# Placement of the last batch's output projections in the software-pipelined low-rank attention loop

A Trainium2 kernel in Tile, reviewed for correctness before it was run.

## The reference

~~~python
import numpy as np
import jax
import jax.numpy as jnp
def _softmax(x, axis=-1):
    return jax.nn.softmax(x, axis=axis)
def _gelu(x):
    return jax.nn.gelu(x, approximate=True)
def _silu(x):
    return jax.nn.silu(x)
def _sigmoid(x):
    return jax.nn.sigmoid(x)
def _layernorm(x, axis=-1, eps=1e-05):
    m = jnp.mean(x, axis=axis, keepdims=True)
    v = jnp.var(x, axis=axis, keepdims=True)
    return (x - m) / jnp.sqrt(v + eps)
def _scatter_add(tgt, idx, src, axis=0):
    return tgt.at[idx].add(src)
def _segment_sum(src, seg, n):
    return jax.ops.segment_sum(src, seg, n)
kernel_name = 'mk_hybrid_d1_jaxref_r8_c8e238'
def setup_inputs(seed: int=0):
    np.random.seed(seed)
    _w = jnp.asarray
    def _L0_attn_a_setup():
        import jax, jax.numpy as jnp
        import numpy as np
        BATCH, SEQ, D_MODEL, N_HEADS, D_HEAD = (2, 256, 256, 16, 128)
        ATTN_SCALE = np.sqrt(D_HEAD).astype(np.float32)
        IGNORE = jnp.float32(-100000.0)
        key = jax.random.key(seed)
        ks = jax.random.split(key, 5)
        init = 1.0 / np.sqrt(D_MODEL)
        return {'x': jax.random.normal(ks[0], (BATCH, SEQ, D_MODEL), jnp.float32), 'W_Q': jax.random.normal(ks[1], (N_HEADS, D_MODEL, D_HEAD), jnp.float32) * init, 'W_K': jax.random.normal(ks[2], (N_HEADS, D_MODEL, D_HEAD), jnp.float32) * init, 'W_V': jax.random.normal(ks[3], (N_HEADS, D_MODEL, D_HEAD), jnp.float32) * init, 'W_O': jax.random.normal(ks[4], (N_HEADS, D_HEAD, D_MODEL), jnp.float32) * init, 'b_Q': jnp.zeros((N_HEADS, D_HEAD), jnp.float32), 'b_K': jnp.zeros((N_HEADS, D_HEAD), jnp.float32), 'b_V': jnp.zeros((N_HEADS, D_HEAD), jnp.float32), 'b_O': jnp.zeros((D_MODEL,), jnp.float32)}
    _L0_attn_a_in = _L0_attn_a_setup()
    def _L0_attn_b_setup():
        import jax, jax.numpy as jnp
        import numpy as np
        EMBED = 256
        HEADS = 16
        NOPE = 128
        VDIM = 128
        ROPE = 64
        Q_HEAD = NOPE + ROPE
        KV_RANK = 64
        BASE = 10000.0
        def _rope(x, offset=0):
            d = x.shape[-1]
            n = x.shape[-2]
            theta = BASE ** (-2.0 * jnp.arange(d // 2, dtype=jnp.float32) / d)
            pos = jnp.arange(n, dtype=jnp.float32) + offset
            ang = pos[:, None] * theta[None, :]
            cos, sin = (jnp.cos(ang), jnp.sin(ang))
            x1 = x[..., 0::2]
            x2 = x[..., 1::2]
            o1 = x1 * cos - x2 * sin
            o2 = x1 * sin + x2 * cos
            return jnp.stack([o1, o2], axis=-1).reshape(x.shape)
        key = jax.random.key(seed)
        ks = jax.random.split(key, 6)
        b, n = (2, 256)
        s = lambda fin: 1.0 / np.sqrt(fin)
        return {'x': jax.random.normal(ks[0], (b, n, EMBED), jnp.float32), 'Wqa': jax.random.normal(ks[1], (EMBED, 64), jnp.float32) * s(EMBED), 'Wqb': jax.random.normal(ks[2], (64, HEADS * Q_HEAD), jnp.float32) * s(64), 'Wkva': jax.random.normal(ks[3], (EMBED, KV_RANK + ROPE), jnp.float32) * s(EMBED), 'Wkvb': jax.random.normal(ks[4], (KV_RANK, HEADS * (NOPE + VDIM)), jnp.float32) * s(KV_RANK), 'Wout': jax.random.normal(ks[5], (HEADS * VDIM, EMBED), jnp.float32) * s(HEADS * VDIM)}
    _L0_attn_b_in = _L0_attn_b_setup()
    def _L0_ffn_setup():
        import jax, jax.numpy as jnp
        import numpy as np
        L, B, D = (256, 1, 256)
        H = 16
        DK, DV = (D // 2, D)
        HDK, HDV = (DK // H, DV // H)
        RATIO = 2
        BASE = 10000.0
        EPS = 1e-05
        def _apply_rotary(x, cos, sin):
            d2 = x.shape[-1] // 2
            x1, x2 = (x[..., :d2], x[..., d2:])
            return jnp.concatenate([x1 * cos - x2 * sin, x2 * cos + x1 * sin], axis=-1)
        key = jax.random.key(seed)
        ks = jax.random.split(key, 8)
        s = 0.02
        return {'x': jax.random.normal(ks[0], (L, B, D), jnp.float32), 'conv_w': jax.random.normal(ks[1], (D, 2), jnp.float32) * 0.5, 'Wq': jax.random.normal(ks[2], (D, DK), jnp.float32) * s, 'Wk': jax.random.normal(ks[3], (D, DK), jnp.float32) * s, 'Wv': jax.random.normal(ks[4], (D, DV), jnp.float32) * s, 'Wg': jax.random.normal(ks[5], (D, DV), jnp.float32) * s, 'router_w': jax.random.normal(ks[6], (H, HDV, RATIO), jnp.float32) * s, 'Wout': jax.random.normal(ks[7], (DV, D), jnp.float32) * s}
    _L0_ffn_in = _L0_ffn_setup()
    _d = {'L0_attn_a_x': _L0_attn_a_in['x'], 'L0_attn_a_W_Q': _L0_attn_a_in['W_Q'], 'L0_attn_a_W_K': _L0_attn_a_in['W_K'], 'L0_attn_a_W_V': _L0_attn_a_in['W_V'], 'L0_attn_a_W_O': _L0_attn_a_in['W_O'], 'L0_attn_a_b_Q': _L0_attn_a_in['b_Q'], 'L0_attn_a_b_K': _L0_attn_a_in['b_K'], 'L0_attn_a_b_V': _L0_attn_a_in['b_V'], 'L0_attn_a_b_O': _L0_attn_a_in['b_O'], 'L0_attn_b_Wqa': _L0_attn_b_in['Wqa'], 'L0_attn_b_Wqb': _L0_attn_b_in['Wqb'], 'L0_attn_b_Wkva': _L0_attn_b_in['Wkva'], 'L0_attn_b_Wkvb': _L0_attn_b_in['Wkvb'], 'L0_attn_b_Wout': _L0_attn_b_in['Wout'], 'L0_ffn_conv_w': _L0_ffn_in['conv_w'], 'L0_ffn_Wq': _L0_ffn_in['Wq'], 'L0_ffn_Wk': _L0_ffn_in['Wk'], 'L0_ffn_Wv': _L0_ffn_in['Wv'], 'L0_ffn_Wg': _L0_ffn_in['Wg'], 'L0_ffn_router_w': _L0_ffn_in['router_w'], 'L0_ffn_Wout': _L0_ffn_in['Wout']}
    _x0 = _d['L0_attn_a_x']
    _d['L0_attn_a_x'] = jax.random.normal(jax.random.fold_in(jax.random.key(seed), 1), (4, 512, 256), dtype=_x0.dtype)
    del _x0
    return _d
def reference(L0_attn_a_x, L0_attn_a_W_Q, L0_attn_a_W_K, L0_attn_a_W_V, L0_attn_a_W_O, L0_attn_a_b_Q, L0_attn_a_b_K, L0_attn_a_b_V, L0_attn_a_b_O, L0_attn_b_Wqa, L0_attn_b_Wqb, L0_attn_b_Wkva, L0_attn_b_Wkvb, L0_attn_b_Wout, L0_ffn_conv_w, L0_ffn_Wq, L0_ffn_Wk, L0_ffn_Wv, L0_ffn_Wg, L0_ffn_router_w, L0_ffn_Wout):
    def _L0_attn_a_ref(x, W_Q, W_K, W_V, W_O, b_Q, b_K, b_V, b_O):
        import jax, jax.numpy as jnp
        import numpy as np
        BATCH, SEQ, D_MODEL, N_HEADS, D_HEAD = (2, 256, 256, 16, 128)
        ATTN_SCALE = np.sqrt(D_HEAD).astype(np.float32)
        IGNORE = jnp.float32(-100000.0)
        q = jnp.einsum('bpd,hde->bphe', x, W_Q) + b_Q
        k = jnp.einsum('bpd,hde->bphe', x, W_K) + b_K
        v = jnp.einsum('bpd,hde->bphe', x, W_V) + b_V
        scores = jnp.einsum('bqhe,bkhe->bhqk', q, k) / ATTN_SCALE
        S = x.shape[1]
        causal = jnp.tril(jnp.ones((S, S), bool))
        scores = jnp.where(causal, scores, IGNORE)
        attn = jax.nn.softmax(scores, axis=-1)
        z = jnp.einsum('bkhe,bhqk->bqhe', v, attn)
        out = jnp.einsum('bqhe,hed->bqd', z, W_O) + b_O
        return out
    def _L0_attn_b_ref(x, Wqa, Wqb, Wkva, Wkvb, Wout):
        import jax, jax.numpy as jnp
        import numpy as np
        EMBED = 256
        HEADS = 16
        NOPE = 128
        VDIM = 128
        ROPE = 64
        Q_HEAD = NOPE + ROPE
        KV_RANK = 64
        BASE = 10000.0
        def _rope(x, offset=0):
            d = x.shape[-1]
            n = x.shape[-2]
            theta = BASE ** (-2.0 * jnp.arange(d // 2, dtype=jnp.float32) / d)
            pos = jnp.arange(n, dtype=jnp.float32) + offset
            ang = pos[:, None] * theta[None, :]
            cos, sin = (jnp.cos(ang), jnp.sin(ang))
            x1 = x[..., 0::2]
            x2 = x[..., 1::2]
            o1 = x1 * cos - x2 * sin
            o2 = x1 * sin + x2 * cos
            return jnp.stack([o1, o2], axis=-1).reshape(x.shape)
        b, n, _ = x.shape
        q = x @ Wqa @ Wqb
        q = q.reshape(b, n, HEADS, Q_HEAD).transpose(0, 2, 1, 3)
        q_nope, q_pe = (q[..., :NOPE], q[..., NOPE:])
        ckv = x @ Wkva
        compressed, k_pe = (ckv[..., :KV_RANK], ckv[..., KV_RANK:])
        k_pe = jnp.broadcast_to(k_pe[:, None], (b, HEADS, n, ROPE))
        kv = compressed @ Wkvb
        kv = kv.reshape(b, n, HEADS, NOPE + VDIM).transpose(0, 2, 1, 3)
        k_nope, v = (kv[..., :NOPE], kv[..., NOPE:])
        q_pe = _rope(q_pe)
        k_pe = _rope(k_pe)
        qf = jnp.concatenate([q_nope, q_pe], axis=-1)
        kf = jnp.concatenate([k_nope, k_pe], axis=-1)
        scale = 1.0 / np.sqrt(Q_HEAD)
        scores = jnp.einsum('bhnd,bhmd->bhnm', qf, kf) * scale
        causal = jnp.tril(jnp.ones((n, n), dtype=bool))
        scores = jnp.where(causal, scores, jnp.finfo(scores.dtype).min)
        attn = jax.nn.softmax(scores, axis=-1)
        out = jnp.einsum('bhnm,bhmd->bhnd', attn, v)
        out = out.transpose(0, 2, 1, 3).reshape(b, n, HEADS * VDIM)
        return out @ Wout
    def _L0_ffn_ref(x, conv_w, Wq, Wk, Wv, Wg, router_w, Wout):
        import jax, jax.numpy as jnp
        import numpy as np
        L, B, D = (256, 1, 256)
        H = 16
        DK, DV = (D // 2, D)
        HDK, HDV = (DK // H, DV // H)
        RATIO = 2
        BASE = 10000.0
        EPS = 1e-05
        def _apply_rotary(x, cos, sin):
            d2 = x.shape[-1] // 2
            x1, x2 = (x[..., :d2], x[..., d2:])
            return jnp.concatenate([x1 * cos - x2 * sin, x2 * cos + x1 * sin], axis=-1)
        x = jnp.transpose(x, (1, 0, 2))
        b, l, d = x.shape
        x_prev = jnp.pad(x, ((0, 0), (1, 0), (0, 0)))[:, :l]
        x = jax.nn.silu(x_prev * conv_w[:, 0] + x * conv_w[:, 1])
        q = jax.nn.silu(x @ Wq)
        k = x @ Wk
        v = x @ Wv
        g = x @ Wg
        q = q.reshape(b, l, H, HDK).transpose(0, 2, 1, 3)
        k = k.reshape(b, l, H, HDK).transpose(0, 2, 1, 3)
        v = v.reshape(b, l, H, HDV).transpose(0, 2, 1, 3)
        inv_freq = 1.0 / BASE ** (jnp.arange(0, HDK, 2, dtype=jnp.float32) / HDK)
        freqs = jnp.arange(l, dtype=jnp.float32)[:, None] * inv_freq[None, :]
        cos, sin = (jnp.cos(freqs), jnp.sin(freqs))
        q = _apply_rotary(q, cos, sin)
        k = _apply_rotary(k, cos, sin)
        logits = jnp.einsum('bhld,hdr->bhlr', v, router_w)
        scores = jax.nn.softmax(logits, axis=-1)
        onehot = jax.nn.one_hot(jnp.argmax(scores, axis=-1), RATIO, dtype=scores.dtype)
        masked_scores = scores * onehot
        masked_ind = onehot
        sum_ind = jnp.cumsum(masked_ind, axis=2)
        norm = jnp.where(sum_ind > 0, 1.0 / jnp.maximum(sum_ind, 1.0), 0.0)[..., None]
        q_exp = q[:, :, :, None, :] * masked_scores[..., None] * norm
        k_exp = k[:, :, :, None, :] * masked_ind[..., None]
        q_exp = q_exp.reshape(b, H, l, RATIO * HDK)
        k_exp = k_exp.reshape(b, H, l, RATIO * HDK)
        qk = jnp.einsum('bhld,bhmd->bhlm', q_exp, k_exp) * HDK ** (-0.5)
        mask = jnp.tril(jnp.ones((l, l), dtype=qk.dtype))
        qk = qk * mask
        o = jnp.einsum('bhlm,bhmd->bhld', qk, v)
        o = o.transpose(0, 2, 1, 3)
        mu = jnp.mean(o, axis=-1, keepdims=True)
        var = jnp.var(o, axis=-1, keepdims=True)
        o = (o - mu) / jnp.sqrt(var + EPS)
        out = jax.nn.silu(g) * o.reshape(b, l, d)
        out = out @ Wout
        return jnp.transpose(out, (1, 0, 2))
    x = L0_attn_a_x
    x = x + _L0_attn_a_ref(_layernorm(x, axis=-1), L0_attn_a_W_Q, L0_attn_a_W_K, L0_attn_a_W_V, L0_attn_a_W_O, L0_attn_a_b_Q, L0_attn_a_b_K, L0_attn_a_b_V, L0_attn_a_b_O)
    x = x + _L0_ffn_ref(_layernorm(x, axis=-1), L0_ffn_conv_w, L0_ffn_Wq, L0_ffn_Wk, L0_ffn_Wv, L0_ffn_Wg, L0_ffn_router_w, L0_ffn_Wout)
    x = x + _L0_attn_b_ref(_layernorm(x, axis=-1), L0_attn_b_Wqa, L0_attn_b_Wqb, L0_attn_b_Wkva, L0_attn_b_Wkvb, L0_attn_b_Wout)
    x = x + _L0_ffn_ref(_layernorm(x, axis=-1), L0_ffn_conv_w, L0_ffn_Wq, L0_ffn_Wk, L0_ffn_Wv, L0_ffn_Wg, L0_ffn_router_w, L0_ffn_Wout)
    return x
_drawn_inputs = setup_inputs
def setup_inputs(seed=0):
    import zlib
    import numpy as np
    out = dict(_drawn_inputs(seed))
    spreads = {'L0_attn_a_b_Q': (0.0, 0.1),
     'L0_attn_a_b_K': (0.0, 0.8),
     'L0_attn_a_b_V': (0.0, 0.1),
     'L0_attn_a_b_O': (0.0, 0.1)}
    factors = {'L0_ffn_conv_w': 8.0,
     'L0_ffn_Wq': 8.0,
     'L0_ffn_Wk': 8.0,
     'L0_ffn_Wv': 8.0,
     'L0_ffn_Wg': 8.0,
     'L0_ffn_router_w': 8.0,
     'L0_ffn_Wout': 8.0}
    for name, (base, spread) in spreads.items():
        noise = np.random.default_rng([zlib.crc32(name.encode()), seed]).standard_normal(out[name].shape)
        drawn = base * np.exp(spread * noise) if base else spread * noise
        out[name] = jnp.asarray(drawn.astype(out[name].dtype))
    for name, factor in factors.items():
        out[name] = (out[name] * factor).astype(out[name].dtype)
    return out
~~~

## The kernel before

This version read memory that it had not written, or went out of bounds:

~~~text
RuntimeError: Attempt to read data for sbuf tensor zTb_10380 (id: 1508) accessed memory that's potentially conflicting with
  - zTb_9382 (line 65, id: 1383)
~~~

Parts that the change does not touch are left out, as marked.

~~~python
import itertools
import math
from contextlib import ExitStack
import numpy as np
import concourse.bass as bass
import concourse.tile as tile
from concourse import mybir
from concourse._compat import with_exitstack
from concourse.masks import make_causal_mask, make_identity
F32 = mybir.dt.float32
I32 = mybir.dt.int32
AF = mybir.ActivationFunctionType
ALU = mybir.AluOpType
AX = mybir.AxisListType
PSUM = bass.MemoryType.PSUM
DRAM = bass.MemoryType.DRAM
P = 128
B, S, D = 4, 512, 256
NT = S // P
DC = D // P
H = 16
DH = 128
RANK = 64
NOPE, ROPE, VDIM = 128, 64, 128
QHEAD = NOPE + ROPE
HDK, HDV = 8, 16
DK, DV = 128, 256
NIN = 2 * DK + 2 * DV + H
EPS = 1e-5
MASK = -1e30
@with_exitstack
def network(ctx: ExitStack, tc: tile.TileContext, ins: dict, out: bass.AP):
    nc = tc.nc
    const = ctx.enter_context(tc.tile_pool(name="const", bufs=1))
    xpool = ctx.enter_context(tc.tile_pool(name="x", bufs=1))
    xtpool = ctx.enter_context(tc.tile_pool(name="xT", bufs=4))
    lnpool = ctx.enter_context(tc.tile_pool(name="ln", bufs=2))
    gpool = ctx.enter_context(tc.tile_pool(name="g", bufs=1))
    wpool = ctx.enter_context(tc.tile_pool(name="w", bufs=1))
    small = ctx.enter_context(tc.tile_pool(name="small", bufs=4))
    bounce = ctx.enter_context(tc.tile_pool(name="bounce", bufs=2, space=DRAM))
    dram = ctx.enter_context(tc.tile_pool(name="dram", bufs=1, space=DRAM))
    psum = ctx.enter_context(tc.tile_pool(name="psum", bufs=1, space=PSUM))
    def ps_sc():
        return psum.tile([P, 512], F32, tag="sc", name="ps_sc", bufs=3)
    def ps_tp():
        return psum.tile([P, 512], F32, tag="tp", name="ps_tp", bufs=2)
    def ps_mm():
        return psum.tile([P, 512], F32, tag="mm", name="ps_mm", bufs=2)
    def ps_pz():
        return psum.tile([P, 512], F32, tag="pz", name="ps_pz")
    ctx.enter_context(tc.manual_schedule())
    x = [
        [xpool.tile([P, D], F32, tag=f"x{b}_{t}", name=f"x{b}_{t}") for t in range(NT)]
# ... lines 55 to 63 left out
    def slot(tag, name, cols=None):
        return wpool.tile([P, slots[tag]], F32, tag=tag, name=name)[:, : cols or slots[tag]]
# ... lines 66 to 69 left out
    ident = const.tile([P, P], F32, name="ident")
    make_identity(nc, ident)
    causal = const.tile([P, P], F32, name="causal")
    make_causal_mask(nc, causal, MASK)
    minus_half = const.tile([P, 8], F32, name="minus_half")
    nc.gpsimd.memset(minus_half, -0.5)
    def new_xT():
        return xtpool.tile([P, DC, S], F32, tag="xT", name="xT")
# ... lines 78 to 98 left out
    def norm(b, take, extra=None, tiles=range(NT), xT=None):
        stats = lnpool.tile([P, NT, 6], F32, name="stats")
        mv = lnpool.tile([P, NT, 2], F32, name="mv")
# ... lines 102 to 105 left out
        rstd = lnpool.tile([P, NT], F32, name="rstd")
        shift = lnpool.tile([P, NT], F32, name="shift")
# ... lines 108 to 115 left out
        def normalise(t):
            xn = lnpool.tile([P, D], F32, name="xn")
# ... lines 118 to 136 left out
    Q = 32
    NQ = P // Q
    NB = NT * (NT + 1) // 2
    first_block = [k * NT - k * (k - 1) // 2 for k in range(NT)]
    def attention_full(events, prologue, prologue_end):
        HG = 4
# ... lines 143 to 161 left out
        bias = wpool.tile([P, 3, H], F32, name="bias")
# ... lines 163 to 172 left out
        bq = wpool.tile([P, H], F32, name="bq")
# ... lines 174 to 219 left out
        def score(u, t):
            if t == 0:
                pr = slot(f"probs{u % 2}", "probs").rearrange("p (t k) -> p t k", t=NT)
                nmax = small.tile([P, 4], F32, tag="nmax", name="nmax")
                total = small.tile([P, 4], F32, tag="total", name="total")
# ... lines 225 to 246 left out
        def divide(u):
            pr, _, total = probs[u]
            inv = small.tile([P, 4], F32, tag="inv", name="inv")
# ... lines 250 to 263 left out
        def carry(u):
            flat = slot(f"turned{u % 2}", "probsT")
            turned[u] = flat.rearrange("p (j n b) -> p j n b", j=NQ, b=Q)
            way = bounce.tile([P, NQ * NB * Q], F32, tag="way", name="way")
# ... lines 268 to 369 left out
    w_in = const.tile([P, DC, NIN], F32, name="w_in")
    w_out = const.tile([P, DC, D], F32, name="w_out")
    conv = const.tile([P, DC, 2], F32, name="conv")
    rot = const.tile([P, 2, B - 1, HDK // 2], F32, name="rot")
    HT = NT // 2
    gslots = dict(w0=HT * DV, w1=HT * DV, cx=DC * HT * P, q=HT * DK, gd=HT * (DV + H))
    gslots.update({f"kv{l}": HT * (DK + DV) for l in range(B)})
    def wide(tag, half, name=None, cols=None):
        tile_ = gpool.tile([P, gslots[tag]], F32, tag=f"{tag}_{half}", name=name or tag)
        return tile_[:, : cols or gslots[tag]]
    def gated_weights():
# ... lines 381 to 388 left out
        rw = gpool.tile([P, DC, 2], F32, name="rw")
        nc.sync.dma_start(rw, ins["f_router"])
        yield
        per_head = gpool.tile([P, DC, H], F32, name="per_head")
# ... lines 393 to 401 left out
        diff = gpool.tile([P, DC], F32, name="diff")
# ... lines 403 to 427 left out
        mean = gpool.tile([P, DC, H], F32, name="mean")
# ... lines 429 to 437 left out
    def gated(layer, l, xT, xT_before, tiles, half, after):
# ... lines 439 to 444 left out
        def little(name, cols, tag=None):
            return gpool.tile([P, HT * H], F32, tag=f"{tag or name}_{half}", name=name)[:, :cols]
# ... lines 447 to 521 left out
        e = gpool.tile([P, B, HT * H], F32, tag=f"e_{half}", name="e")[:, :, : nt * H]
# ... lines 523 to 549 left out
        a = gpool.tile([P, B, HT * H], F32, tag=f"a_{half}", name="a")[:, :, : nt * H]
# ... lines 551 to 640 left out
    OCT = H // 8
    lower, upper = slice(0, RANK), slice(RANK, P)
    tables = dram.tile([P, 3 * S], F32, name="tables")
    to_queries = dram.tile([P, OCT * S], F32, name="to_queries")
    to_output = [dram.tile([P, 4 * D], F32, name=f"to_output{o}") for o in range(OCT)]
    def lowrank_weights():
# ... lines 647 to 659 left out
        wout = []
        places = [("kv1", 1), ("kv2", 0), ("kv2", 1), ("kv3", 0), ("kv3", 1), ("q", 0)]
        for i, place in enumerate(places):
            h0, h1 = 3 * i, min(H, 3 * i + 3)
            part = wide(*place, "wout", (h1 - h0) * D).rearrange("p (h d) -> p h d", d=D)
# ... lines 665 to 728 left out
    def attention_lowrank(xTs, events):
# ... lines 730 to 775 left out
            for i in range(3):
                nc.gpsimd.memset(lw["probs"][t][i][:, t * P + (i + 1) * 32 :], 0.0)
        def rotated(first, second, ps):
            rank, straight = (p.rearrange("p (i q) -> p i q", q=32) for p in ps)
            t1, t2 = (
                slot(tag, "turns", S).rearrange("p (i q) -> p i q", q=32)
                for tag in ("wq0", lw["turn"])
            )
            nc.vector.tensor_tensor(t1, straight, lw["cos"], ALU.mult)
            nc.vector.tensor_tensor(t2, straight, lw["sin"], ALU.mult)
            nc.scalar.copy(first[lower], rank[lower])
            nc.scalar.copy(second[upper], rank[upper])
            def rest():
                nc.vector.stream_shuffle(t2, t2, partner)
                nc.gpsimd.tensor_tensor(second[lower], t1[lower], t2[lower], ALU.add)
                nc.gpsimd.tensor_tensor(first[upper], t1[upper], t2[upper], ALU.add)
            return rest
        def compress_queries(b):
            qas[b] = slot("wk0", "qa")
            ps = ps_mm()
            for c in range(DC):
                nc.tensor.matmul(
                    ps,
                    lhsT=lw["wqa"][:, c].rearrange("p i r -> p (i r)"),
                    rhs=xTs[b][:, c, :],
                    start=(c == 0),
                    stop=(c == DC - 1),
                )
            nc.scalar.activation(qas[b], ps, AF.Copy, scale=scale)
        def compress_keys(b):
            pk = [ps_mm() for _ in range(2)]
            for i in range(2):
                for c in range(DC):
                    nc.tensor.matmul(
                        pk[i],
                        lhsT=lw["wkv"][:, c, i].rearrange("p i r -> p (i r)"),
                        rhs=xTs[b][:, c, :],
                        start=(c == 0),
                        stop=(c == DC - 1),
                    )
            keys[b] = [slot(f"{tag}{b % 2}", f"kTb{s}") for s, tag in enumerate(("qT", "kT"))]
            rotated(*(k.rearrange("p (i q) -> p i q", q=32) for k in keys[b]), pk)()
        def compress_values(b):
            vals[b] = rests[b % 2].rearrange("p (t r) -> p t r", t=NT)
            pc = ps_mm()
            for t in range(NT):
                for c in range(DC):
                    nc.tensor.matmul(
                        pc[:, t * RANK : (t + 1) * RANK],
                        lhsT=xTs[b][:, c, t * P : (t + 1) * P],
                        rhs=lw["wkv"][:, c, 0, 0, :],
                        start=(c == 0),
                        stop=(c == DC - 1),
                    )
            nc.vector.tensor_copy(vals[b], pc[:, : NT * RANK].rearrange("p (t r) -> p t r", r=RANK))
        def project(b, o, p):
            if p == 0:
                queries[b, o] = [
                    slot(tag, f"qTb{s}").rearrange("p (i h q) -> p i h q", h=4, q=32)
                    for s, tag in enumerate((("queries", "probs0")[o % 2], f"v{o % 2}"))
                ]
            pq = [ps_mm() for _ in range(2)]
            for ps, half in zip(pq, (lower, upper)):
                nc.tensor.matmul(
                    ps,
                    lhsT=lw["wq"][half, o, p].rearrange("r s k -> r (s k)"),
                    rhs=qas[b][half, :],
                    start=True,
                    stop=True,
                )
            q = queries[b, o]
            return rotated(q[0][:, :, p, :], q[1][:, :, p, :], pq)
        sums, rests = {}, {}
        def score(u, i):
            b, o, s, t = units[u]
            q, kT, probs = queries[b, o][s], keys[b][s], lw["probs"][t]
            if i == 0:
                nmax = small.tile([P, 4], F32, tag="nmax", name="nmax")
                total = small.tile([P, 4], F32, tag="total", name="total")
                sums[u] = nmax, total
            nmax, total = sums[u]
            m = t * P + (i + 1) * 32
            ps = ps_sc()[:, :m]
            nc.tensor.matmul(
                ps,
                lhsT=q[:, m // 32 - 1].rearrange("p h q -> p (h q)"),
                rhs=kT[:, :m],
                start=True,
                stop=True,
            )
            nc.vector.tensor_tensor_reduce(
                ps, ps, lw["mask"][:, S - m :], -1.0, 3.0e38, ALU.add, ALU.min, nmax[:, i : i + 1]
            )
            nc.scalar.activation(
                probs[i][:, :m],
                ps,
                AF.Exp,
                bias=nmax[:, i : i + 1],
                scale=-1.0,
                accum_out=total[:, i : i + 1],
            )
        def divide(u):
            t = units[u][3]
            probs = lw["probs"][t]
            inv = small.tile([P, 4], F32, tag="inv", name="inv")
            nc.vector.reciprocal(inv, sums.pop(u)[1])
            for i in range(4):
                m = t * P + (i + 1) * 32
                nc.gpsimd.tensor_scalar(
                    probs[i][:, :m], probs[i][:, :m], inv[:, i : i + 1], 1.0, ALU.mult, ALU.mult
                )
        def turn(u, k):
            t = units[u][3]
            pt = ps_tp()
            for i in range(4):
                nc.tensor.transpose(
                    pt.rearrange("p (h i q) -> p h i q", h=4, i=4)[:, :, i, :],
                    lw["probs"][t][i][:, k * P : (k + 1) * P],
                    ident,
                )
            to = lw["probsT"][k][:, t % 2, :]
            if k == 1 and t > 1:
                nc.vector.tensor_copy(to, pt)
            else:
                nc.scalar.copy(to, pt)
        quads, turns = {}, itertools.count()
        open_bank = []
        def values(u, k):
            b, o, s, t = units[u]
            if k == 0:
                open_bank.append(ps_pz())
            pz = open_bank[-1]
            first = 0 if k < t else 1
            for i in range(2):
                nc.tensor.matmul(
                    pz[i * RANK : (i + 1) * RANK, first * 256 :],
                    lhsT=vals[b][:, k, :],
                    rhs=lw["probsT"][k][:, first:, i * 256 : (i + 1) * 256],
                    start=(k == 0),
                    stop=(k == t),
                )
            if k == t:
                if s == 0:
                    quads[b, o, t // 2] = slot(f"zT{1 + next(turns) % 3}", "zTb").rearrange(
                        "p (s n) -> p s n", s=2
                    )
                nc.vector.tensor_copy(quads[b, o, t // 2][:, s, :], open_bank.pop())
        def output(b, o, t):
            po = ps_mm()
            for i in range(4):
                nc.tensor.matmul(
                    po[:, :D],
                    lhsT=quads[b, o, t // 2][:, i // 2, t % 2 * D + i % 2 * P :][:, :P],
                    rhs=lw["wvo"][o][:, i, :],
                    start=(i == 0),
                    stop=(i == 3),
                )
            nc.vector.tensor_tensor(x[b][t], x[b][t], po[:, :D], ALU.add)
        def prologue(i):
            stage = i - H * B
            if i == H * (B - 1):
                load_first()
            elif stage == -4:
                load_queries()
            elif stage == -3:
                load_angles()
                compress_queries(0)
            elif stage == -2:
                lw["turn"] = "probs_2"
                project(0, 0, 0)()
            elif stage == -1:
                load_keys()
                project(0, 0, 2)()
            elif stage == 0:
                project(0, 0, 3)()
                buffers()
                probs_of(0, [split(f"squares{k}", k) for k in range(2)])
                probs_of(3, [slot("probs1", "probs3")])
        def prologue_end(i):
            stage = i - H * B
            if stage == -2:
                project(0, 0, 1)()
            elif stage == -1:
                compress_keys(0)
        plan = [[[] for _ in range(4)] for _ in range(n + 3)]
        def at(u, i, what, *args):
            plan[u][i].append((what, args))
        def project_at(u, i, *pair):
            at(u, i, lambda: later.append(project(*pair)))
        for q, (b, o) in enumerate(octets):
            u = 8 * q
            if q + 1 < len(octets):
                places = ((0, 1), (1, 2), (2, 1), (3, 0)) if q + 2 == len(octets) else ((1, 0), (3, 1), (5, 0), (6, 1))
                for p, (j, i) in enumerate(places):
                    project_at(u + j, i, *octets[q + 1], p)
            if b + 1 < B:
                places = (9, 1), (9, 3), (11, 0), (11, 3)
            elif o == 0:
                places = (7, 1), (7, 3), (15, 1), (15, 3)
            else:
                places = (2, 2), (2, 3), (10, 0), (10, 1)
            for t, (j, i) in enumerate(places):
                at(u + j, i, output, b, o, t)
            if o == 0 and b + 1 < B:
                for what, j in ((compress_queries, 7), (compress_keys, 10), (compress_values, 11)):
                    at(u + j, 3, what, b + 1)
        beside_at = ((1, 1, 0, 1), (1, 1, 1, 1), (1, 2, 1, 1), (1, 2, 2, 2))
        later = []
        def loop(former):
            for u in range(n + 3):
                b, jb = divmod(u, per_batch)
                if u in (1, 2):
                    former(n + u)
                    if u == 1:
                        lw["turn"] = "wk1"
                        probs_of(1, [slot("zT0", "probs1")])
                        probs_of(2, [slot("probs_2", "probs2")])
                        rests.update(enumerate(split(f"turned{k}", 2 + k) for k in range(2)))
                        compress_values(0)
                    else:
                        load_last()
                events(u, b, jb)
                for i in range(4):
                    ks = [i] if b < B - 1 else [2 * i, 2 * i + 1]
                    for k in ks:
                        if u > 2 and k <= units[u - 3][3] and units[u - 3][3] % 2:
                            values(u - 3, k)
                    if b < B - 1:
                        score(u, i)
                    for k in ks:
                        if 1 < u < n + 2 and k <= units[u - 2][3]:
                            turn(u - 2, k)
                    if B - 1 == b:
                        score(u, i)
                    if i == 0 and 0 < u <= n:
                        divide(u - 1)
                    if later:
                        later.pop()()
                    for what, args in plan[u][i]:
                        what(*args)
                    beside(beside_at[units[u][3]][i] if b < B - 1 else 3 if jb > 7 else 2)
        return prologue, prologue_end, loop
    HALVES = [range(HT), range(HT, NT)]
    gated_in = [{}, {}]
    lowrank_in = {}
    complete = set()
    def keep_lowrank(b):
        def take(xT):
            lowrank_in[b] = xT
        return take
    def finished(layer, l):
        complete.add((layer, l))
        if layer == 0 and l > 1:
            norms.add(norm(l, keep_lowrank(l)))
        return
        yield
    def then_gated(layer, l, after=None):
        def take(xT):
            gated_in[layer][l] = xT
            halves = [
                gated(layer, l, xT, gated_in[layer].get(l - 1), HALVES[half], half, after)
                for half in range(2)
            ]
            work.add(in_turn(*halves), finished(layer, l))
        return take
    def last_half(xT):
        gated_in[1][B - 1] = xT
        work.add(gated(1, B - 1, xT, gated_in[1][B - 2], HALVES[0], 0, store))
    def last_quarters(xT):
        jobs = [gated(1, B - 1, xT, gated_in[1][B - 2], [t], t % 2, store) for t in HALVES[1]]
        work.add(in_turn(*jobs))
    def during_full(i, b, h):
        if (b, h) == (0, 1):
            work.add(gated_weights(), lowrank_weights())
        if b and b < B and h == 6:
            norms.add(norm(b - 1, then_gated(0, b - 1)))
        if (b, h) == (B - 1, 0):
            assert (0, 0) in complete
            norms.add(norm(0, keep_lowrank(0)))
    def during_lowrank(u, b, jb):
        if u == 0:
            assert (0, 1) in complete
            norms.add(norm(1, keep_lowrank(1)))
        if u == 3:
            norms.add(norm(B - 1, then_gated(0, B - 1)))
        if (b, jb) == (B - 1, 11):
            norms.add(norm(B - 1, last_half, tiles=HALVES[0]))
        if 0 < b < B and jb == 4:
            norms.add(norm(b - 1, then_gated(1, b - 1, store)))
    def store(b, t):
        nc.sync.dma_start(out[b, t * P : (t + 1) * P, :], x[b][t])
    prologue, prologue_end, loop = attention_lowrank(lowrank_in, during_lowrank)
    loop(attention_full(during_full, prologue, prologue_end))
    while norms.jobs:
        beside()
    norms.add(norm(B - 1, last_quarters, tiles=HALVES[1], xT=gated_in[1][B - 1]))
    while norms.jobs or work.jobs:
        beside()
def _constants():
    f = np.float32
    j = np.arange(ROPE // 2, dtype=f)
    theta = f(10000.0) ** (f(-2.0) * j / f(ROPE))
    ang = (np.arange(S, dtype=f)[None, :] * theta[:, None].astype(f)).astype(f)
    c, s = np.cos(ang).astype(f), np.sin(ang).astype(f)
    cos = np.concatenate([np.ones((RANK, S), f), c, c])
    sin = np.concatenate([np.zeros((RANK, S), f), -s, s])
    inv = f(1.0) / f(10000.0) ** (np.arange(0, HDK, 2, dtype=f) / f(HDK))
    ang = (np.arange(1, B, dtype=f)[:, None] * inv[None, :].astype(f)).astype(f)
    rot = np.stack([np.cos(ang), np.sin(ang)]).astype(f)
    return {"c_cos": cos, "c_sin": sin, "c_rot": rot}
def _layout(inp):
    def rows(w):
        return w.reshape(-1, P, w.shape[-1]).transpose(1, 0, 2)
    def a(name):
        return np.asarray(inp[name])
    def heads(w):
        return w.transpose(1, 0, 2).reshape(D, H * DH)
    wqb = a("L0_attn_b_Wqb").reshape(RANK, H, QHEAD)
    wkvb = a("L0_attn_b_Wkvb").reshape(RANK, H, NOPE + VDIM)
    wkva = a("L0_attn_b_Wkva")
    pe = wkva[:, RANK:]
    even, odd = np.arange(0, ROPE, 2), np.arange(1, ROPE, 2)
    straight, swapped = np.concatenate([even, odd]), np.concatenate([odd, even])
    qpe = wqb[:, :, NOPE:]
    wv = a("L0_ffn_Wv")
    laid = {
        "x": a("L0_attn_a_x"),
        "a_wq": rows(heads(a("L0_attn_a_W_Q"))),
        "a_wk": rows(heads(a("L0_attn_a_W_K"))),
        "a_wv": rows(heads(a("L0_attn_a_W_V"))),
        "a_wo": a("L0_attn_a_W_O").transpose(1, 0, 2),
        "a_b": np.stack([a("L0_attn_a_b_Q").T, a("L0_attn_a_b_K").T, a("L0_attn_a_b_V").T], axis=1),
        "a_bo": a("L0_attn_a_b_O"),
        "b_wqa": rows(a("L0_attn_b_Wqa")),
        "b_wkva": rows(np.concatenate([wkva[:, :RANK], pe[:, straight], pe[:, swapped]], axis=1)),
        "b_wqpe": np.stack([qpe[:, :, straight], qpe[:, :, swapped]], axis=1),
        "b_wqT": wqb[:, :, :NOPE].transpose(2, 1, 0),
        "b_wkT": wkvb[:, :, :NOPE].transpose(2, 1, 0),
        "b_wvT": wkvb[:, :, NOPE:].transpose(2, 1, 0),
        "b_wout": rows(a("L0_attn_b_Wout")),
        "f_in": rows(np.concatenate([a("L0_ffn_Wq"), a("L0_ffn_Wk"), wv, a("L0_ffn_Wg")], axis=1)),
        "f_wvT": rows(wv.T),
        "f_router": rows(a("L0_ffn_router_w").reshape(DV, 2)),
        "f_out": rows(a("L0_ffn_Wout")),
        "f_conv": rows(a("L0_ffn_conv_w")),
    }
    laid.update(_constants())
    return {k: np.ascontiguousarray(v) for k, v in laid.items()}
def kernel(**inputs):
    import concourse.bacc as bacc
    from concourse.bass_utils import run_bass_kernel_spmd
    laid = _layout(inputs)
    nc = bacc.Bacc("TRN2", target_bir_lowering=False, num_devices=1)
    arrays, ins = {}, {}
    for name, v in laid.items():
        arrays[f"in_{name}_dram"] = v
        ins[name] = nc.dram_tensor(
            f"in_{name}_dram", v.shape, mybir.dt.from_np(v.dtype), kind="ExternalInput"
        ).ap()
    out = nc.dram_tensor("out_0_dram", (B, S, D), F32, kind="ExternalOutput").ap()
    with tile.TileContext(nc) as tc:
        network(tc, ins, out)
    r = run_bass_kernel_spmd(nc, [arrays], core_ids=[0])
    return r.results[0]["out_0_dram"]
~~~

## The change

The low-rank attention runs as one hand-ordered pipeline: each trip of `loop` scores one unit, normalises the previous one, transposes the one before that, and multiplies values for the unit three trips back. The output projections are dropped into chosen sub-steps through `plan`. The last batch takes query tiles 0 and 1 of all heads first, so that the closing gated layer can start early, and handles two key blocks per sub-step. The change moves its final two output projections to sub-steps 1 and 2 of the last trip, after the value products they consume.

~~~diff
--- before.py
+++ after.py
@@ -972,9 +972,9 @@
                 places = (9, 1), (9, 3), (11, 0), (11, 3)
             elif o == 0:
                 places = (7, 1), (7, 3), (15, 1), (15, 3)
             else:
-                places = (2, 2), (2, 3), (10, 0), (10, 1)
+                places = (2, 2), (2, 3), (10, 1), (10, 2)
             for t, (j, i) in enumerate(places):
                 at(u + j, i, output, b, o, t)
             if o == 0 and b + 1 < B:
                 for what, j in ((compress_queries, 7), (compress_keys, 10), (compress_values, 11)):
~~~

## The check

The check is the build for the chip, then a run in the instruction-level simulator with its race detector on. The run must end, and the outputs must be finite and agree with the reference within bounds. The ways it can end:

A. it passes
B. a data race: two accesses to the same memory (SBUF, PSUM or DRAM) that nothing orders, a PSUM bank conflict among them
C. a semaphore race: a wait that different increments can meet, or an increment or clear that is not ordered with a wait and can change what the wait sees
D. deadlock or hang: instructions wait on each other for ever, whether the build finds the cycle, the simulator stops, or the run times out
E. NaN or inf turns up in an output or on the way
F. wrong values: finite, but they differ from the reference by more than the check allows
G. a read of memory that was never written or still holds another tile's data, or an access out of bounds
H. the build refuses the kernel: no space, an operand or instruction that the hardware rules do not allow, or a check of the builder such as low-precision accumulation
I. the chip stops the program with an error

## The review, before the run

The order of the last batch's units is in omitted lines, but the visible code fixes it. Octet 0's outputs for t=0,1 stand at relative trips 7 and 7. Octet 1's stand at relative trip 10, and `norm(B - 1, last_half, tiles=HALVES[0])` starts at 11. `values(v, ·)` runs at trip v+3, so relative units 0..7 must all have t in {0,1} and units 8..15 all have t in {2,3}. `values` runs only for odd t and reads both halves of `probsT[k]`, so the heavy half must run t = 2,3,2,3,2,3,2,3.

**The edited place.** The last octet starts at u=56, so (10,1) and (10,2) are trip 66, and `plan` has n+3 = 67 rows. There `ks` is [0,1] at i=0 and [2,3] at i=1. `values(63, 3)` therefore writes `quads[b, o, t // 2][:, s, :]` at i=1, ahead of the plan calls of that sub-step. The old (10,0) read the s=1 half before this copy, which matches the reported `zTb` conflict. The new places are right.

**Other outputs.**
- Octet 0, t=0,1: complete at (6,0), read at (7,1). Safe.
- Octet 1, t=0,1: complete at (10,0), read at (10,2). Safe.
- Octet 0, t=2,3: complete at (14,1), read at (15,1). Safe.

**`zT1..3`.** The sixteenth quad reuses the slot of the thirteenth, whose outputs were issued at trip 7. Safe.

**`probsT`.** `values(u-3, k)` comes before `turn(u-2, k)` within each `ks`. Safe.

**PSUM.** The two value groups write partitions 0..63 and 64..127 of one bank. By the Trainium skill's PSUM page, zero regions are per bank and 32-partition quadrant, so neither start clears the other. `po` takes one of two `mm` banks and is read at once.

**`lw["probs"][t]`: least trust.** There is one visible buffer set per t. `score`, `divide` and `turn` all index it by t alone. In earlier batches t appears to repeat every four units, so `turn(u-2)` finishes before the buffer is scored again.

In the last batch t repeats every two units. `score(u)` and `turn(u-2)` then use the same buffer in the same trip. The code puts `score(u, i)` after the turns of sub-step i, but with `ks = [2 * i, 2 * i + 1]` only k=0 and k=1 are turned at i=0. That suffices for t ≤ 1. For t=2 and 3 it does not.

Take relative trip 10, where unit 8 is being turned and unit 10 scored, both with t=2:
1. i=0: `turn(8, 0)`, `turn(8, 1)`, then `score(10, 0)` writes `probs[0][:, :288]`, since m = 2·128+32.
2. i=1: `turn(8, 2)` reads columns 256:384 of all four `probs[i]`. Columns 256:288 of `probs[0]` now hold unit 10's unnormalised exponentials.

With t=3, m is 416 and both k=2 and k=3 are turned late, so columns 256:416 are foreign. Turned units 8..13 are hit, which is 12 of 16 heads, for the first 32 queries of tiles 2 and 3 of the last batch.

Tile's dependency tracking orders these accesses exactly as emitted, so there is no race. They lie in one tile with every byte written, so there is no ownership error. The values are finite because each exponential is at most 1.

The error is large: the row sums have not been divided out, perhaps a factor of 20. The attention output of those 64 rows should be off by several times its size, and the gated layer carries this on. The earlier run stopped at the quad read and could not show it.

**Tail.** `last_quarters` starts after the loop, when every output has been issued. Its gated body is not shown, which leaves some risk.

Chances: A 14%, B 1%, C 1%, D 2%, E 1%, F 75%, G 4%, H 1%, I 1%.

Forecast: F.

## The result

The version gave wrong values.

~~~text
output 0 (4, 512, 256): relative error 3.734e-02 (under 2e-2 is asked for); farthest at (3, 403, 52): -19.951356887817383 for 37.09882354736328
~~~

## The repair

A later version passed the same check. Against the failing version:

~~~diff
--- before.py
+++ after.py
@@ -951,68 +951,75 @@
                 buffers()
                 probs_of(0, [split(f"squares{k}", k) for k in range(2)])
                 probs_of(3, [slot("probs1", "probs3")])
         def prologue_end(i):
             stage = i - H * B
             if stage == -2:
                 project(0, 0, 1)()
             elif stage == -1:
                 compress_keys(0)
-        plan = [[[] for _ in range(4)] for _ in range(n + 3)]
+        first, turns_of, plan = ([[[] for _ in range(4)] for _ in range(n + 2)] for _ in range(3))
         def at(u, i, what, *args):
             plan[u][i].append((what, args))
+        for u, (b, o, s, t) in enumerate(units):
+            for k in range(t + 1):
+                if b < B - 1:
+                    turns_of[u + 2][k].append((turn, (u, k)))
+                elif t < 2:
+                    first[u + 2][0].append((turn, (u, k)))
+                else:
+                    j, i = ((1, 2), (1, 3), (2, 0), (2, 0))[k]
+                    first[u + j][i].append((turn, (u, k)))
+                if t % 2:
+                    j, i = (3, k) if b < B - 1 else (2, 1) if t < 2 else (2, (0, 0, 1, 2)[k])
+                    first[u + j][i].append((values, (u, k)))
         def project_at(u, i, *pair):
             at(u, i, lambda: later.append(project(*pair)))
         for q, (b, o) in enumerate(octets):
             u = 8 * q
             if q + 1 < len(octets):
                 places = ((0, 1), (1, 2), (2, 1), (3, 0)) if q + 2 == len(octets) else ((1, 0), (3, 1), (5, 0), (6, 1))
                 for p, (j, i) in enumerate(places):
                     project_at(u + j, i, *octets[q + 1], p)
             if b + 1 < B:
                 places = (9, 1), (9, 3), (11, 0), (11, 3)
             elif o == 0:
-                places = (7, 1), (7, 3), (15, 1), (15, 3)
+                places = (7, 1), (7, 3), (14, 1), (14, 3)
             else:
-                places = (2, 2), (2, 3), (10, 1), (10, 2)
+                places = (1, 2), (1, 3), (9, 2), (9, 3)
             for t, (j, i) in enumerate(places):
                 at(u + j, i, output, b, o, t)
             if o == 0 and b + 1 < B:
                 for what, j in ((compress_queries, 7), (compress_keys, 10), (compress_values, 11)):
                     at(u + j, 3, what, b + 1)
         beside_at = ((1, 1, 0, 1), (1, 1, 1, 1), (1, 2, 1, 1), (1, 2, 2, 2))
         later = []
         def loop(former):
-            for u in range(n + 3):
+            for u in range(n + 2):
                 b, jb = divmod(u, per_batch)
                 if u in (1, 2):
                     former(n + u)
                     if u == 1:
                         lw["turn"] = "wk1"
                         probs_of(1, [slot("zT0", "probs1")])
                         probs_of(2, [slot("probs_2", "probs2")])
                         rests.update(enumerate(split(f"turned{k}", 2 + k) for k in range(2)))
                         compress_values(0)
                     else:
                         load_last()
                 events(u, b, jb)
                 for i in range(4):
-                    ks = [i] if b < B - 1 else [2 * i, 2 * i + 1]
-                    for k in ks:
-                        if u > 2 and k <= units[u - 3][3] and units[u - 3][3] % 2:
-                            values(u - 3, k)
-                    if b < B - 1:
+                    for what, args in sorted(first[u][i], key=lambda entry: entry[0] is turn):
+                        what(*args)
+                    if u < n:
                         score(u, i)
-                    for k in ks:
-                        if 1 < u < n + 2 and k <= units[u - 2][3]:
-                            turn(u - 2, k)
-                    if B - 1 == b:
-                        score(u, i)
+                    for what, args in turns_of[u][i]:
+                        what(*args)
                     if i == 0 and 0 < u <= n:
                         divide(u - 1)
                     if later:
                         later.pop()()
                     for what, args in plan[u][i]:
                         what(*args)
                     beside(beside_at[units[u][3]][i] if b < B - 1 else 3 if jb > 7 else 2)
         return prologue, prologue_end, loop
     HALVES = [range(HT), range(HT, NT)]
@@ -1052,19 +1059,19 @@
         if (b, h) == (B - 1, 0):
             assert (0, 0) in complete
             norms.add(norm(0, keep_lowrank(0)))
     def during_lowrank(u, b, jb):
         if u == 0:
             assert (0, 1) in complete
             norms.add(norm(1, keep_lowrank(1)))
         if u == 3:
             norms.add(norm(B - 1, then_gated(0, B - 1)))
-        if (b, jb) == (B - 1, 11):
+        if (b, jb) == (B - 1, 10):
             norms.add(norm(B - 1, last_half, tiles=HALVES[0]))
         if 0 < b < B and jb == 4:
             norms.add(norm(b - 1, then_gated(1, b - 1, store)))
     def store(b, t):
         nc.sync.dma_start(out[b, t * P : (t + 1) * P, :], x[b][t])
     prologue, prologue_end, loop = attention_lowrank(lowrank_in, during_lowrank)
     loop(attention_full(during_full, prologue, prologue_end))
     while norms.jobs:
         beside()
~~~

## Which parts matter

Each of these was run through the same check:

- the repair without its part at lines 1061 to 1061 (from `if (b, jb) == (B - 1, 11):`) of the failing version: passed the check
- only the part of the repair at lines 960 to 963 (from `plan = [[[] for _ in range(4)] for _ in range(n + 3)]`) of the failing version: was refused by the build ("IndexError: list index out of range /   line 1149, in kernel: network(tc, ins, out) /   line 1079, in network: prologue, prologue_end, loop = attention_lowrank(lowrank_in, during_lowrank)")
- only the part of the repair at lines 974 to 976 (from `places = (7, 1), (7, 3), (15, 1), (15, 3)`) of the failing version: read memory that it had not written, or went out of bounds ("RuntimeError: Attempt to read data for sbuf tensor zTb_9676 (id: 1427) accessed memory that's potentially conflicting with /   - zTb_8850 (line 65, id: 1326)")
- only the part of the repair at lines 985 to 985 (from `for u in range(n + 3):`) of the failing version: gave wrong values ("output 0 (4, 512, 256): relative error 3.918e-02 (under 2e-2 is asked for); farthest at (3, 403, 15): 67.36857604980469 for 15.468961715698242")
- the repair without its part at lines 974 to 976 (from `places = (7, 1), (7, 3), (15, 1), (15, 3)`) of the failing version: was refused by the build ("IndexError: list index out of range /   line 1144, in kernel: network(tc, ins, out) /   line 1074, in network: prologue, prologue_end, loop = attention_lowrank(lowrank_in, during_lowrank)")
- the repair without its part at lines 985 to 985 (from `for u in range(n + 3):`) of the failing version: was refused by the build ("IndexError: list index out of range /   line 1144, in kernel: network(tc, ins, out) /   line 1075, in network: loop(attention_full(during_full, prologue, prologue_end))")

## Why

The fault is in the loop body, which the change does not touch. In the last batch these lines run in this order:

`ks = [i] if b < B - 1 else [2 * i, 2 * i + 1]`
`turn(u - 2, k)` for each `k` in `ks`
`if B - 1 == b:` / `score(u, i)`

Both `score` and `turn` pick their buffer by `lw["probs"][t]`, so two units with the same t share it. The list of units is left out. The deadlines of the outputs and of `last_half`, with `values` pairing each odd t with the even t turned before it, imply that relative units 8 to 15 of the last batch run t = 2,3,2,3,2,3,2,3. Then `score(u)` and `turn(u - 2)` use one buffer in one trip, in relative trips 10 to 15.

At i=0 only blocks k=0 and k=1 have been turned when `score(u, 0)` overwrites `probs[0][:, :m]`, with m = t·128 + 32. Blocks 2 and 3 are turned at i=1.
- For t=2, m is 288. The turn of k=2 then reads columns 256:288 of `probs[0]` from the newer unit.
- For t=3, m is 416. The turns of k=2 and k=3 read columns 256:416 from it.

Those columns hold exponentials of four other heads, not yet divided by their row sums. `score(u, 1)` comes after all the turns, so only `probs[0]` suffers, which holds the first 32 queries of a tile. The rows at risk are 256:288 and 384:416 of batch 3. The farthest element, (3, 403, 52), lies at 403 = 3·128 + 19, inside the second range. The run with only the loop's range changed is also farthest in row 403.

The edited line is sound. It moves the reads of the last quad after the copy that completes it, which removed the earlier `zTb` conflict. That earlier stop had hidden the wrong values.

The cure lies in the new schedule together with the new loop body. For t of 2 or 3 in the last batch, each block k up to k = t is turned at `((1, 2), (1, 3), (2, 0), (2, 0))[k]`. Blocks 2 and 3 are in `first[u + 2][0]`, which the loop drains before that trip's `score`. So all of the unit's blocks have been read before `probs[0]` is rewritten. This removes the overwrite itself.

The rest follows from the shorter pipeline:
- `values` for the last batch moves up to two trips after its unit, so the loop needs n + 2 trips. Leaving n + 3 in the loop gives an IndexError.
- The tables have n + 2 = 66 rows, so the old place 56 + 10 = 66 is out of range. That explains the IndexError both with only the tables changed and with the output places left out.
- The new output places alone read a `zTb` too early under the old loop.
- n + 2 trips alone drop trip 66, with the last value products and two outputs. The overwriting trips still run and the values stay wrong.
- The earlier `last_half` norm is unrelated; the repair passes without it.

A smaller repair, not run, would turn all blocks of `units[u - 2]` before `score(u, 0)` in the last batch and keep each `values(u - 3, k)` ahead of `turn(u - 2, k)`.

No run isolates the reordered turns from the rest of the schedule. One farthest element per run does not show that the other rows at risk are wrong, or that no others are.

## On a chip

Yes, a chip would give the same kind of wrong result. The overwrite is part of the emitted program order, so correctly synchronised engines carry it out faithfully and the transposes read another unit's exponentials. This rests on the kernel's code; no run on a chip is shown.

## The review in hindsight

The review was right in both letter and cause. The deciding step was to recover the last batch's order of units from the output deadlines, see that t repeats every two units there, and then compare i=0 with `ks = [2 * i, 2 * i + 1]`: "`turn(8, 2)` reads columns 256:384 of all four `probs[i]`. Columns 256:288 of `probs[0]` now hold unit 10's unnormalised exponentials." It also predicted the rows, the first 32 queries of tiles 2 and 3 of the last batch, and the reported element falls there. It rightly cleared the edited line and saw that the earlier stop had hidden this.

Its sizes were guesses: "perhaps a factor of 20" and "off by several times its size" are not confirmed by the single relative error of 3.734e-02 over the whole output.

## What to carry to other kernels

When a software pipeline reorders its units for one phase, recompute how many trips pass before each buffer is reused, and check the order inside the trip where the new write meets the old reads. With two blocks packed into a sub-step, a write placed after the first pair does not wait for the second. An overwrite in program order inside one tile, with the accesses ordered, raises no race or ownership error, so in a run it shows in the values. Decode the farthest index into tile and row group, because it can single out the buffer.
